# A change to a kernel

A Trainium2 kernel in raw Bass for eight cores. Each change is traced through the code before it is run; then its result is given, and at the end why.

## The inputs

From the reference program:

~~~python
kernel_name = 'mk_prb_d1_jaxref_4096_d99dc6'
def setup_inputs(seed: int = 0):
    np.random.seed(seed)
    _w = jnp.asarray
    def _L0_attn_setup():
        import jax, jax.numpy as jnp
        import numpy as np
        import math
        NUM_HEADS = 32
        HEAD_DIM = 128
        HIDDEN = NUM_HEADS * HEAD_DIM
        BATCH = 2
        SEQ = 2048
        def _alibi_slopes(n_heads):
            closest_pow2 = 2 ** math.floor(math.log2(n_heads))
            base = 2.0 ** (-2.0 ** (-(math.log2(closest_pow2) - 3)))
            slopes = [base ** i for i in range(1, closest_pow2 + 1)]
            if closest_pow2 != n_heads:
                extra_base = 2.0 ** (-2.0 ** (-(math.log2(2 * closest_pow2) - 3)))
                n_extra = min(closest_pow2, n_heads - closest_pow2)
                slopes += [extra_base ** i for i in range(1, 2 * n_extra + 1, 2)]
            return jnp.asarray(slopes, dtype=jnp.float32)
        key = jax.random.key(seed)
        k1, k2, k3, k4 = jax.random.split(key, 4)
        hidden_states = jax.random.normal(k1, (BATCH, SEQ, HIDDEN), dtype=jnp.float32)
        Wq = jax.random.normal(k2, (HIDDEN, HIDDEN), dtype=jnp.float32) * 0.02
        Wkv = jax.random.normal(k3, (HIDDEN, 2 * HEAD_DIM), dtype=jnp.float32) * 0.02
        Wo = jax.random.normal(k4, (HIDDEN, HIDDEN), dtype=jnp.float32) * 0.02
        return {'hidden_states': hidden_states, 'Wq': Wq, 'Wkv': Wkv, 'Wo': Wo}
    _L0_attn_in = _L0_attn_setup()
    def _L0_ffn_setup():
        import jax, jax.numpy as jnp
        import numpy as np
        BLOCK = 32
        key = jax.random.key(seed)
        k1, k2, k3 = jax.random.split(key, 3)
        B, S, I, O = (2, 2048, 4096, 4096)
        A = jax.random.normal(k1, (B, S, I), dtype=jnp.float32)
        w_q = jax.random.randint(k2, (O, I), 0, 255, dtype=jnp.int32)
        scales = jax.random.uniform(k3, (O, I // BLOCK), dtype=jnp.float32) * 0.05
        return {'A': A, 'w_q': w_q, 'scales': scales}
    _L0_ffn_in = _L0_ffn_setup()
    _d = {
        "L0_attn_hidden_states": _L0_attn_in["hidden_states"],
        "L0_attn_Wq": _L0_attn_in["Wq"],
        "L0_attn_Wkv": _L0_attn_in["Wkv"],
        "L0_attn_Wo": _L0_attn_in["Wo"],
        "L0_ffn_w_q": _L0_ffn_in["w_q"],
        "L0_ffn_scales": _L0_ffn_in["scales"],
    }
    _x0 = _d["L0_attn_hidden_states"]
    _d["L0_attn_hidden_states"] = jax.random.normal(jax.random.fold_in(jax.random.key(seed), 1), (4, 2048, 4096), dtype=_x0.dtype)
    del _x0
    return _d
~~~

## The kernel

This version passes the check below. Parts that the changes do not touch are left out, as marked.

~~~python
import math
from contextlib import ExitStack
import numpy as np
import concourse.bass as bass
import concourse.mybir as mybir
from concourse.bass_utils import run_bass_kernel_spmd
F32 = mybir.dt.float32
BF16 = mybir.dt.bfloat16
I32 = mybir.dt.int32
AF = mybir.ActivationFunctionType
ALU = mybir.AluOpType
B, S, D = 4, 2048, 4096
NH, HD = 32, 128
NT = 16
ATT_SCALE = 1.0 / math.sqrt(HD)
RING = 5
UPFRONT = 4
ESLOTS = 8
LAG = 2
SPAN_MAX = 54.0
UNDERFLOW = 104.0
def _alibi_slopes(n_heads):
    cp2 = 2 ** math.floor(math.log2(n_heads))
    base = 2.0 ** (-2.0 ** (-(math.log2(cp2) - 3)))
    slopes = [base ** i for i in range(1, cp2 + 1)]
    if cp2 != n_heads:
        eb = 2.0 ** (-2.0 ** (-(math.log2(2 * cp2) - 3)))
        ne = min(cp2, n_heads - cp2)
        slopes += [eb ** i for i in range(1, 2 * ne + 1, 2)]
    return np.asarray(slopes, dtype=np.float64)
SLOPES = _alibi_slopes(NH)
def chrono_q(half, j):
    return 2 * j + half
def chrono_k(half, kb):
    return 2 * kb + half if kb < 8 else (2 * (kb - 8) - 1 + half) % NT
def perm_chrono_blocks(half):
    return [chrono_k(half, kb) for kb in range(NT)]
# ... lines 38 to 49 left out
    units, tiles, segs = [], [], []
    n_mask = 0
# ... lines 52 to 92 left out
UNITS, TILES, SEGS = attention_plan()
NTILES = len(TILES)
NSEG = len(SEGS)
def build_bias(half):
    out = np.zeros((128, NSEG), dtype=np.float64)
    p = np.arange(128, dtype=np.float64)
    for n, (h, r, kb, a, b) in enumerate(SEGS):
        w = q_tile_blocks(h)
        j0 = 4 * r + a // w * w
        shift = chrono_q(half, j0) * 128 + (2 * (w - 1) + 1) * 64 - 0.5
        ck = chrono_k(half, kb)
        if ck > chrono_q(half, 4 * r + b - 1):
            out[:, n] = -30000.0
        else:
            out[:, n] = SLOPES[h] * (ck * 128 + p - shift)
    return out.astype(np.float32)
def build_masks():
    return np.triu(np.ones((128, 128), dtype=np.float32))
SEMS = ("xld00", "xld01", "xld10", "xld11", "xld20", "xld21", "bias", "masks", "ident", "wkv", "panel2", "ring0", "ring1", "ring2", "ring3", "ring4",
        "xt0", "xt1", "sc0", "sc1", "sc2", "out0", "out1",
        "ones", "eps", "bn", "std", "rcp", "xn", "xtr", "xev", "kvmm", "kvev", "vtr", "vtev",
        "q0mm", "q0ev", "qmm", "qev", "smm", "exp", "mask", "av", "rec", "norm", "deq", "fmm", "omm", "oev")
def build_nc():
    nc = bass.Bass("TRN2", target_bir_lowering=False)
    x_d = nc.dram_tensor("x", [S, D], F32, kind="ExternalInput").ap()
    xt_d = nc.dram_tensor("xt", [D, 1024], F32, kind="ExternalInput").ap()
    wq_d = nc.dram_tensor("wq", [NH, 128, D], F32, kind="ExternalInput").ap()
    wkv_d = nc.dram_tensor("wkv", [128, 2 * D], F32, kind="ExternalInput").ap()
    wo_d = nc.dram_tensor("wo", [32, 128, D], F32, kind="ExternalInput").ap()
    wqi_d = nc.dram_tensor("wqi", [32, 128, D], I32, kind="ExternalInput").ap()
    scales_d = nc.dram_tensor("scales", [32, 128, 128], F32, kind="ExternalInput").ap()
    ident_d = nc.dram_tensor("ident", [128, 128], F32, kind="ExternalInput").ap()
    masks_d = nc.dram_tensor("masks", [128, 128], F32, kind="ExternalInput").ap()
    bias_d = nc.dram_tensor("bias", [128, NSEG], F32, kind="ExternalInput").ap()
    out_d = nc.dram_tensor("out", [D, 1024], F32, kind="ExternalOutput").ap()
    with ExitStack() as stk:
        en = stk.enter_context
        sem = {k: en(nc.semaphore(k)) for k in SEMS}
        xnt = en(nc.sbuf_tensor("xnt", [128, 32 * 1024], BF16))
        kt = en(nc.sbuf_tensor("kt", [128, NT * 128], BF16))
        vt = en(nc.sbuf_tensor("vt", [128, NT * 128], BF16))
        ident = en(nc.sbuf_tensor("ident_s", [128, 128], BF16))
        ones = en(nc.sbuf_tensor("ones_s", [128, 128], BF16))
        masks = en(nc.sbuf_tensor("masks_s", [128, 128], BF16))
        bias = en(nc.sbuf_tensor("bias_s", [128, NSEG], F32))
        scl = en(nc.sbuf_tensor("scl", [128, 3 * 128], F32))
        ring = [en(nc.sbuf_tensor(f"ring{i}_s", [128, D], BF16)) for i in range(2)]
        st1 = ExitStack()
        en1 = st1.enter_context
        en1(nc.sbuf_tensor("qat_first", [128, UPFRONT * 1024], BF16))
        xn_tm = en1(nc.sbuf_tensor("xn_tm", [128, 2 * 2048], BF16))
        xnt_o = en1(nc.sbuf_tensor("xnt_o", [128, 2 * 32 * 256], BF16))
        wkv = en1(nc.sbuf_tensor("wkv_s", [128, 2 * D], BF16))
        xblk = en1(nc.sbuf_tensor("xblk", [128, 3 * D], F32))
        vtmp = en1(nc.sbuf_tensor("vtmp", [128, 256], BF16))
        lnst = en1(nc.sbuf_tensor("lnst", [128, 2 * 48], F32))
        lnag = en1(nc.sbuf_tensor("lnag", [128, 4], F32))
        lnsd = en1(nc.sbuf_tensor("lnsd", [128, 4], F32))
        eps = en1(nc.sbuf_tensor("eps_s", [128, 1], F32))
        psA_tr = en1(nc.psum_tensor("psA_tr", [128, 2048], BF16))
        psA_k = en1(nc.psum_tensor("psA_k", [128, 512], F32))
        psA_v = en1(nc.psum_tensor("psA_v", [128, 512], F32))
        psA_vt = en1(nc.psum_tensor("psA_vt", [128, 1024], BF16))
        st1.close()
        qat = en(nc.sbuf_tensor("qat", [128, NH * 1024], BF16))
        ring += [en(nc.sbuf_tensor(f"ring{i}_s", [128, D], BF16)) for i in range(2, RING)]
        st2 = ExitStack()
        en2 = st2.enter_context
        expb = en2(nc.sbuf_tensor("expb", [128, ESLOTS * 512], BF16))
        recb = en2(nc.sbuf_tensor("recb", [128, 512], F32))
        ps_sc = en2(nc.psum_tensor("ps_sc", [128, 1024], F32))
        ps_av = en2(nc.psum_tensor("ps_av", [128, 1024], F32))
        ps_sum = en2(nc.psum_tensor("ps_sum", [128, 1024], F32))
        ps_q = en2(nc.psum_tensor("ps_q", [128, 1024], F32))
        st2.close()
        xt = en(nc.sbuf_tensor("xt_s", [128, 2 * 1024], F32))
        outst = en(nc.sbuf_tensor("outst", [128, 2 * 1024], F32))
        ps_o = en(nc.psum_tensor("ps_o", [128, 4 * 1024], F32))
        def panel_source(n):
            if n < 32:
                return wq_d[n]
            return (wqi_d if n % 2 == 0 else wo_d)[(n - 32) // 2]
        def ring_slot(n):
            return n if n < 2 else (n - 3) % RING
        def ring_landed(n):
            if n == 2:
                return sem["panel2"], 16
            k = ring_slot(n)
            return sem[f"ring{k}"], 16 if n < 2 else ((n - 3) // RING + 1 + (k < 2)) * 16
        def panel(n):
            return xnt_o[:, 8192:8192 + D] if n == 2 else ring[ring_slot(n)][:]
        stage_jobs = {
# ... lines 185 to 217 left out
        q0_jobs = [j for j in all_jobs if j[0] == "q"]
        kv_order = [j[1] for j in all_jobs if j[0] == "kv"]
        assert kv_order == [j[1] for j in all_jobs if j[0] == "vt"]
        def q0_count(h):
            return max(n for n, j in enumerate(q0_jobs) if j[1] == h) + 1
        def sync_program(e):
            for t in range(NT):
                for f in range(2):
                    if t >= 3:
                        e.wait_ge(sem["xn"], 2 * (t - 3) + f + 1)
                    e.dma_start(out=xblk[:, t % 3 * D + f * 2048:t % 3 * D + (f + 1) * 2048],
                                in_=x_d[t * 128:(t + 1) * 128, f * 2048:(f + 1) * 2048]).then_inc(
                                    sem[f"xld{t % 3}{f}"], 16)
            e.dma_start(out=bias[:], in_=bias_d).then_inc(sem["bias"], 16)
            for ob in range(3):
                e.dma_start(out=scl[:, ob * 128:(ob + 1) * 128], in_=scales_d[ob]).then_inc(sem[f"sc{ob}"], 16)
            e.wait_ge(sem["norm"], 64)
            e.wait_ge(sem["av"], NTILES)
            for ob in range(2):
                e.dma_start(out=xt[:, ob * 1024:(ob + 1) * 1024],
                            in_=xt_d[ob * 128:(ob + 1) * 128, :]).then_inc(sem[f"xt{ob}"], 16)
            for ob in range(32):
                e.wait_ge(sem["oev"], 2 * ob + 2)
                b = ob % 2
                e.dma_start(out=out_d[ob * 128:(ob + 1) * 128, :],
                            in_=outst[:, b * 1024:(b + 1) * 1024]).then_inc(sem[f"out{b}"], 16)
                if ob + 3 < 32:
                    e.wait_ge(sem["deq"], ob + 1)
                    e.dma_start(out=scl[:, ob % 3 * 128:(ob % 3 + 1) * 128],
                                in_=scales_d[ob + 3]).then_inc(sem[f"sc{ob % 3}"], 16)
                if ob + 2 < 32:
                    e.dma_start(out=xt[:, b * 1024:(b + 1) * 1024],
                                in_=xt_d[(ob + 2) * 128:(ob + 3) * 128, :]).then_inc(sem[f"xt{b}"], 16)
            for b in range(2):
                e.wait_ge(sem[f"out{b}"], 16 * 16)
        def gpsimd_program(e):
            e.memset(eps[:], 1e-5).then_inc(sem["eps"], 1)
            e.memset(ones[:], 1.0).then_inc(sem["ones"], 1)
            e.dma_start(out=ident[:], in_=ident_d).then_inc(sem["ident"], 16)
            e.wait_ge(sem["xld11"], 16)
            e.dma_start(out=panel(0), in_=panel_source(0)).then_inc(sem["ring0"], 16)
            e.wait_ge(sem["xld01"], 2 * 16)
            e.dma_start(out=panel(1), in_=panel_source(1)).then_inc(sem["ring1"], 16)
            e.wait_ge(sem["xld21"], 2 * 16)
            e.dma_start(out=panel(2), in_=panel_source(2)).then_inc(sem["panel2"], 16)
            e.wait_ge(sem["q0mm"], q0_count(0))
            e.dma_start(out=panel(3), in_=panel_source(3)).then_inc(ring_landed(3)[0], 16)
            e.wait_ge(sem["xld21"], 3 * 16)
            e.dma_start(out=wkv[:], in_=wkv_d).then_inc(sem["wkv"], 16)
            e.dma_start(out=masks[:], in_=masks_d).then_inc(sem["masks"], 16)
            e.wait_ge(sem["xld01"], 5 * 16)
            for n in range(4, 96):
                if n == 4:
                    e.wait_ge(sem["q0mm"], q0_count(1))
                elif n == 5:
                    e.wait_ge(sem["xn"], 32)
                elif n >= 8:
                    m = n - RING
                    if m < UPFRONT:
                        e.wait_ge(sem["q0mm"], q0_count(m))
                    elif m < 32:
                        e.wait_ge(sem["qmm"], 2 * (m - UPFRONT + 1))
                    elif m % 2 == 0:
                        e.wait_ge(sem["fmm"], (m - 32) // 2 + 1)
                    else:
                        e.wait_ge(sem["omm"], 2 * ((m - 32) // 2 + 1))
                e.dma_start(out=panel(n), in_=panel_source(n)).then_inc(ring_landed(n)[0], 16)
        def vector_program(e):
            def statistics(t, c0, c1):
                b3, b2 = t % 3, t % 2
                if c0 == 0:
                    if t >= 2:
                        e.wait_ge(sem["rcp"], t - 1)
                for c in range(c0, c1):
                    if c % 4 == 0:
                        e.wait_ge(sem[f"xld{b3}{c // 4}"], (t // 3 + 1) * 16)
                    ins = e.bn_stats(lnst[:, b2 * 48 + c * 6:b2 * 48 + (c + 1) * 6],
                                     xblk[:, b3 * D + c * 512:b3 * D + (c + 1) * 512])
                if c1 == 8:
                    ins.then_inc(sem["bn"], 1)
                    e.wait_ge(sem["bn"], 2 * t + 1)
                    if t >= 2:
                        e.wait_ge(sem["xn"], 2 * (t - 1))
                    e.bn_aggr(lnag[:, 2 * b2:2 * b2 + 2], lnst[:, b2 * 48:(b2 + 1) * 48]).then_inc(sem["bn"], 1)
# ... lines 302 to 304 left out
            def apply(t):
                e.wait_ge(sem["rcp"], t + 1)
                for f in range(2):
                    hb = 2 * t + f
                    if hb >= 2:
                        e.wait_ge(sem["xtr"], 2 * (hb - 1))
                    e.tensor_scalar(xn_tm[:, f * 2048:(f + 1) * 2048],
                                    xblk[:, t % 3 * D + f * 2048:t % 3 * D + (f + 1) * 2048],
                                    lnag[:, t % 2 * 2:t % 2 * 2 + 1], lnsd[:, 2 + t % 2:3 + t % 2],
                                    ALU.subtract, ALU.mult).then_inc(sem["xn"], 1)
# ... lines 315 to 326 left out
            def reciprocal_part(u, k):
                b = u % 2
                if k == 0:
                    e.wait_ge(sem["av"], UNITS[u]["last"] + 1)
                    if u >= 1:
                        e.wait_ge(sem["norm"], u)
                e.reciprocal(recb[:, k * 128:(k + 1) * 128],
                             ps_sum[:, b * 512 + k * 128:b * 512 + (k + 1) * 128]).then_inc(sem["rec"], 1)
            def normalize(u):
                b, c0 = u % 2, UNITS[u]["h"] * 1024 + UNITS[u]["r"] * 512
                e.wait_ge(sem["rec"], 4 * (u + 1))
                e.tensor_tensor(qat[:, c0:c0 + 512], ps_av[:, b * 512:(b + 1) * 512], recb[:],
                                ALU.mult).then_inc(sem["norm"], 1)
            def mask_tile(t):
                e.wait_ge(sem["exp"], t["T"] + 1)
                c0 = t["T"] % ESLOTS * 512 + t["diag"] * 128
                e.tensor_tensor(expb[:, c0:c0 + 128], expb[:, c0:c0 + 128], masks[:],
                                ALU.mult).then_inc(sem["mask"], 1)
            def dequant(ob):
                n = 32 + 2 * ob
                e.wait_ge(*ring_landed(n))
                e.wait_ge(sem[f"sc{ob % 3}"], (ob // 3 + 1) * 16)
                w = panel(n).rearrange("p (t c) -> p t c", c=128)
                s = bass.AP(scl, ob % 3 * 128, [[3 * 128, 128], [0, 32], [1, 128]])
                e.scalar_tensor_tensor(w, w, 128.0, s, ALU.subtract, ALU.mult).then_inc(sem["deq"], 1)
            e.wait_ge(sem["masks"], 16)
            for unit in UNITS:
                u = unit["u"]
                masked = [t for t in TILES[unit["first"]:unit["last"] + 1] if t["diag"] is not None]
                done = 0 if u >= 1 else 5
                for t in masked:
                    while done < min(t["T"] - unit["first"] - LAG, 5):
                        if done < 4:
                            reciprocal_part(u - 1, done)
                        else:
                            normalize(u - 1)
                        done += 1
                    mask_tile(t)
                while done < 5:
                    if done < 4:
                        reciprocal_part(u - 1, done)
                    else:
                        normalize(u - 1)
                    done += 1
                if u in (61, 63):
                    dequant((u - 61) // 2)
            for k in range(4):
                reciprocal_part(63, k)
            normalize(63)
            for ob in range(32):
                b = ob % 2
                e.wait_ge(sem[f"xt{b}"], (ob // 2 + 1) * 16)
                if ob >= 2:
                    e.wait_ge(sem[f"out{b}"], (ob // 2) * 16)
                for c in range(2):
                    e.wait_ge(sem["omm"], 2 * ob + c + 1)
                    p0 = (ob % 4) * 1024 + c * 512
                    e.tensor_tensor(outst[:, b * 1024 + c * 512:b * 1024 + (c + 1) * 512], ps_o[:, p0:p0 + 512],
                                    xt[:, b * 1024 + c * 512:b * 1024 + (c + 1) * 512],
                                    ALU.add).then_inc(sem["oev"], 1)
                if ob + 2 < 32:
                    dequant(ob + 2)
        def scalar_program(e):
            def kv_evac(pair):
                i = kv_order.index(pair)
                e.wait_ge(sem["kvmm"], i + 1)
                e.copy(kt[:, pair * 256:(pair + 1) * 256], psA_k[:, 0:256])
                if i >= 1:
                    e.wait_ge(sem["vtr"], i)
                e.copy(vtmp[:], psA_v[:, 0:256]).then_inc(sem["kvev"], 1)
            def v_evac(pair):
                e.wait_ge(sem["vtr"], kv_order.index(pair) + 1)
                e.copy(vt[:, pair * 256:(pair + 1) * 256], psA_vt[:, 0:256]).then_inc(sem["vtev"], 1)
            def root(t):
                e.wait_ge(sem["bn"], 2 * t + 2)
# ... lines 402 to 407 left out
                e.wait_ge(sem["q0mm"], n + 1)
                e.mul(qat[:, h * 1024 + pair * 256:h * 1024 + (pair + pairs) * 256],
                      ps_q[:, n % 2 * 512:n % 2 * 512 + pairs * 256], ATT_SCALE).then_inc(sem["q0ev"], 1)
            def stage_evacs(t, g):
                for job, _, after in stage_share(t, g):
                    if after == job_matmuls(job):
                        if job[0] == "kv":
                            kv_evac(job[1])
                        elif job[0] == "vt":
                            v_evac(job[1])
                        else:
                            q0_evac(job)
# ... lines 420 to 424 left out
                    e.wait_ge(sem["q0mm"], q0_count(2))
# ... lines 426 to 441 left out
            def q_evac(n):
                e.wait_ge(sem["qmm"], n + 1)
                h, c = UPFRONT + n // 2, n % 2
                e.mul(qat[:, h * 1024 + c * 512:h * 1024 + (c + 1) * 512], ps_q[:, c * 512:(c + 1) * 512],
                      ATT_SCALE).then_inc(sem["qev"], 1)
            e.wait_ge(sem["bias"], 16)
            for t in TILES:
                T = t["T"]
                e.wait_ge(sem["smm"], T + 1)
                if T >= ESLOTS:
                    e.wait_ge(sem["av"], T + 1 - ESLOTS)
                for a, b, col in t["segs"]:
                    ins = e.activation(expb[:, T % ESLOTS * 512 + a * 128:T % ESLOTS * 512 + b * 128],
                                       ps_sc[:, T % 2 * 512 + a * 128:T % 2 * 512 + b * 128], AF.Exp,
                                       bias=bias[:, col:col + 1])
                ins.then_inc(sem["exp"], 1)
                for n in q_done_after(T):
                    q_evac(n)
        first_tile = [min(t["T"] for t in TILES if t["h"] == h) for h in range(NH)]
        spare = [sum(0.259 + 0.107 * (b - a) for a, b, _ in t["segs"]) * 1.8 - 0.162 * (t["hi"] - t["lo"])
                 for t in TILES]
        q_done = [0]
        for t in TILES:
            T, h = t["T"], t["h"]
            even = 64 * (NH - UPFRONT) * sum(max(v, 0) for v in spare[:T + 1]) / sum(max(v, 0) for v in spare)
            due = 64 * (NH - UPFRONT)
            if h + 1 < NH:
                part = (T + 1 - first_tile[h]) / (first_tile[h + 1] - first_tile[h])
                due = 64 * max(h + 1 - UPFRONT + part, 0)
            q_done.append(int(min(max(even, due), 64 * (NH - UPFRONT))))
        def q_share(T):
            return range(q_done[T], q_done[T + 1])
        def q_done_after(T):
            return [m // 32 for m in q_share(T) if m % 32 == 31]
        def tensor_program(e):
            def x_transpose(t, g):
                gid = t * 4 + g
                e.wait_ge(sem["xn"], 2 * t + g // 2 + 1)
                if gid >= 2:
                    e.wait_ge(sem["xev"], gid - 1)
                for i in range(8):
                    c0 = (g * 8 + i) * 128
                    ins = e.transpose(psA_tr[:, g % 2 * 1024 + i * 128:g % 2 * 1024 + (i + 1) * 128],
                                      xn_tm[:, c0:c0 + 128], ident[:])
                ins.then_inc(sem["xtr"], 1)
            def kv_project(pair, a, b):
                if a == 0:
# ... lines 489 to 510 left out
                        e.wait_ge(sem["q0ev"], n - 1)
# ... lines 512 to 516 left out
                    ins.then_inc(sem["q0mm"], 1)
            def stage_matmuls(t, g):
                for job, a, b in stage_share(t, g):
                    if job[0] == "kv":
                        kv_project(job[1], a, b)
                    elif job[0] == "vt":
                        v_transpose(job[1])
                    else:
                        q0_project(job, a, b)
            def v_transpose(pair):
# ... lines 527 to 530 left out
                for i in range(2):
                    ins = e.transpose(psA_vt[:, i * 128:(i + 1) * 128], vtmp[:, i * 128:(i + 1) * 128], ident[:])
                ins.then_inc(sem["vtr"], 1)
            e.wait_ge(sem["ident"], 16)
            for t in range(NT):
# ... lines 536 to 540 left out
            def q_matmuls(share):
                for m in share:
                    n, dt = m // 32, m % 32
                    h, c = UPFRONT + n // 2, n % 2
                    if dt == 0:
                        if c == 0:
                            e.wait_ge(*ring_landed(h))
                        if n >= 2:
                            e.wait_ge(sem["qev"], n - 1)
                        else:
                            e.wait_ge(sem["q0ev"], len(q0_jobs))
                    ins = e.matmul(ps_q[:, c * 512:(c + 1) * 512], panel(h)[:, dt * 128:(dt + 1) * 128],
                                   xnt[:, dt * 1024 + c * 512:dt * 1024 + (c + 1) * 512],
                                   start=(dt == 0), stop=(dt == 31))
                    if dt == 31:
                        ins.then_inc(sem["qmm"], 1)
            def scores(t):
                T, h, r = t["T"], t["h"], t["r"]
                if T == UNITS[t["u"]]["first"]:
                    if h < UPFRONT:
                        e.wait_ge(sem["q0ev"], len(q0_jobs))
                    else:
                        e.wait_ge(sem["qev"], 2 * (h - UPFRONT) + r + 1)
                if T >= 2:
                    e.wait_ge(sem["exp"], T - 1)
                q0 = h * 1024 + r * 512
                e.matmul(ps_sc[:, T % 2 * 512 + t["lo"] * 128:T % 2 * 512 + t["hi"] * 128],
                         kt[:, t["kb"] * 128:(t["kb"] + 1) * 128],
                         qat[:, q0 + t["lo"] * 128:q0 + t["hi"] * 128],
                         start=True, stop=True).then_inc(sem["smm"], 1)
            def weighted_sum(t):
                T, u = t["T"], t["u"]
                b = u % 2
                first, last = T == UNITS[u]["first"], T == UNITS[u]["last"]
                e.wait_ge(sem["exp"], T + 1)
                if t["diag"] is not None:
                    e.wait_ge(sem["mask"], t["n_mask"])
                if first and u >= 2:
                    e.wait_ge(sem["norm"], u - 1)
                for ps, lhsT in ((ps_av, vt[:, t["kb"] * 128:(t["kb"] + 1) * 128]), (ps_sum, ones[:])):
                    for i, (lo, hi) in enumerate(t["runs"]):
                        ins = e.matmul(ps[:, b * 512 + lo * 128:b * 512 + hi * 128], lhsT,
                                       expb[:, T % ESLOTS * 512 + lo * 128:T % ESLOTS * 512 + hi * 128],
                                       start=(first and i == 0), stop=(last and i == len(t["runs"]) - 1))
                ins.then_inc(sem["av"], 1)
            e.wait_ge(sem["vtev"], 8)
            e.wait_ge(sem["ones"], 1)
            for T in range(NTILES + LAG):
                if T < NTILES:
                    scores(TILES[T])
                    q_matmuls(q_share(T))
                if T >= LAG:
                    weighted_sum(TILES[T - LAG])
            for ob in range(32):
                nf, no = 32 + 2 * ob, 33 + 2 * ob
                p0 = (ob % 4) * 1024
                e.wait_ge(sem["deq"], ob + 1)
                if ob == 0:
                    e.wait_ge(sem["exp"], NTILES)
                elif ob < 4:
                    e.wait_ge(sem["qev"], 2 * (NH - UPFRONT))
                    e.wait_ge(sem["norm"], 64)
                else:
                    e.wait_ge(sem["oev"], 2 * (ob - 3))
                for dt in range(32):
                    for c in range(2):
                        ins = e.matmul(ps_o[:, p0 + c * 512:p0 + (c + 1) * 512],
                                       panel(nf)[:, dt * 128:(dt + 1) * 128],
                                       xnt[:, dt * 1024 + c * 512:dt * 1024 + (c + 1) * 512],
                                       start=(dt == 0), stop=False)
                ins.then_inc(sem["fmm"], 1)
                e.wait_ge(*ring_landed(no))
                e.wait_ge(sem["norm"], 64)
                for h in range(NH):
                    for c in range(2):
                        ins = e.matmul(ps_o[:, p0 + c * 512:p0 + (c + 1) * 512],
                                       panel(no)[:, h * 128:(h + 1) * 128],
                                       qat[:, h * 1024 + c * 512:h * 1024 + (c + 1) * 512],
                                       start=False, stop=(h == NH - 1))
                        if h == NH - 1:
                            ins.then_inc(sem["omm"], 1)
        with nc.Block() as block:
            block.sync(sync_program)
# ... lines 624 to 672 left out
~~~

## The check

Each version is built for the chip and then run in the instruction-level simulator with its race detector on. The run must end, and the outputs must be finite and agree with the reference within bounds. A version can fail by a data race, a semaphore race, a deadlock, NaN or inf, wrong values, a read of memory that it has not written, or a refusal by the build. The simulator fills memory that was never written with NaN and refuses most reads of bytes that still belong to an earlier tile. The race detector takes semaphore waits and drains, with what follows from them, as order. Queue order serves between TensorE's matmuls and transposes, except in the row-tile case below; on another engine it does not order a compute instruction's write after an earlier compute instruction's read, whatever the distance. It also counts as data races, when nothing orders them, two engines on one PSUM bank and 32-partition quadrant, reads included; two matmuls from different row tiles of one tiling mode into one bank and quadrant; and two Pool instructions in which different Q7 cores both read or both write the same 16 partitions, the cores being counted from each operand's start partition. A wait on an engine's compute instruction covers its earlier compute instructions. Most reads of SBUF or PSUM bytes last written under another tensor's name are refused, padding included.

## Change 1, to the kernel above

~~~diff
--- before.py
+++ after.py
@@ -16,9 +16,10 @@
 RING = 5
 UPFRONT = 4
 ESLOTS = 8
-LAG = 2
+LAG = 3
 SPAN_MAX = 54.0
 UNDERFLOW = 104.0
+VECTOR_SUMS = (32, 63)
 def _alibi_slopes(n_heads):
     cp2 = 2 ** math.floor(math.log2(n_heads))
     base = 2.0 ** (-2.0 ** (-(math.log2(cp2) - 3)))
@@ -93,6 +94,55 @@
 UNITS, TILES, SEGS = attention_plan()
 NTILES = len(TILES)
 NSEG = len(SEGS)
+def summed_by_vector(u):
+    return VECTOR_SUMS[0] <= u < VECTOR_SUMS[1]
+def fill_plan():
+    n_panels = NH - UPFRONT + 32
+    need, own = [], []
+    for t in TILES:
+        unit = UNITS[t["u"]]
+        blocks, length = t["hi"] - t["lo"], unit["last"] + 1 - unit["first"]
+        scalar = sum(0.26 + 0.107 * (b - a) for a, b, _ in t["segs"])
+        vector = (0.22 if t["diag"] is not None else 0.0) + 4.4 / length
+        if summed_by_vector(t["u"]):
+            vector += 0.06 + 0.135 * blocks + 1.8 / length
+        need.append(max(scalar, vector))
+        own.append((2 if summed_by_vector(t["u"]) else 3) * 0.054 * blocks)
+    lo, hi = 0.0, 10.0
+    for _ in range(60):
+        k = (lo + hi) / 2
+        if sum(max(k * n - o, 0.0) for n, o in zip(need, own)) < n_panels * 64 * 0.218:
+            lo = k
+        else:
+            hi = k
+    even = [0.0]
+    for n, o in zip(need, own):
+        even.append(even[-1] + max(hi * n - o, 0.0))
+    even = [v * n_panels * 64 / even[-1] for v in even]
+    first_tile = [min(t["T"] for t in TILES if t["h"] == h) for h in range(NH)]
+    def end(i):
+        return next(T for T in range(NTILES) if even[T + 1] >= min(64 * (i + 1), n_panels * 64) - 0.5)
+    order, n_q, n_f = [], 0, 0
+    for i in range(n_panels):
+        q_left = NH - UPFRONT - n_q
+        due = any(end(min(i + 1 + k, n_panels - 1)) > first_tile[UPFRONT + n_q + k] - 3 for k in range(q_left))
+        if n_f == 32 or (q_left and due):
+            order.append(("q", UPFRONT + n_q))
+            n_q += 1
+        else:
+            order.append(("f", n_f))
+            n_f += 1
+    bounds = [(0, 0)] + [(first_tile[h] - 2, 64 * (order.index(("q", h)) + 1)) for h in range(UPFRONT, NH)]
+    done = []
+    for T in range(NTILES + 1):
+        v = even[T]
+        for (t0, v0), (t1, v1) in zip(bounds, bounds[1:]):
+            if t0 <= T and v0 <= v1:
+                v = max(v, min(v0 + (v1 - v0) * (T - t0) / (t1 - t0), v1))
+        done.append(max(int(v), done[-1] if done else 0))
+    done[-1] = n_panels * 64
+    return order, done
+FILL, FILL_DONE = fill_plan()
 def build_bias(half):
     out = np.zeros((128, NSEG), dtype=np.float64)
     p = np.arange(128, dtype=np.float64)
@@ -109,9 +159,10 @@
 def build_masks():
     return np.triu(np.ones((128, 128), dtype=np.float32))
 SEMS = ("xld00", "xld01", "xld10", "xld11", "xld20", "xld21", "bias", "masks", "ident", "wkv", "panel2", "ring0", "ring1", "ring2", "ring3", "ring4",
-        "xt0", "xt1", "sc0", "sc1", "sc2", "out0", "out1",
+        "xt0", "xt1", "xr0", "xr1", "fst0", "fst1", "sc0", "sc1", "sc2", "out0", "out1",
         "ones", "eps", "bn", "std", "rcp", "xn", "xtr", "xev", "kvmm", "kvev", "vtr", "vtev",
-        "q0mm", "q0ev", "qmm", "qev", "smm", "exp", "mask", "av", "rec", "norm", "deq", "fmm", "omm", "oev")
+        "q0mm", "q0ev", "fill", "qev", "fev", "smm", "exp", "mask", "acc", "merge", "high", "low", "usum", "av", "rec", "norm", "deq", "omm",
+        "oev")
 def build_nc():
     nc = bass.Bass("TRN2", target_bir_lowering=False)
     x_d = nc.dram_tensor("x", [S, D], F32, kind="ExternalInput").ap()
@@ -124,6 +175,7 @@
     ident_d = nc.dram_tensor("ident", [128, 128], F32, kind="ExternalInput").ap()
     masks_d = nc.dram_tensor("masks", [128, 128], F32, kind="ExternalInput").ap()
     bias_d = nc.dram_tensor("bias", [128, NSEG], F32, kind="ExternalInput").ap()
+    part_d = nc.dram_tensor("part", [D, 1024], F32, kind="Internal").ap()
     out_d = nc.dram_tensor("out", [D, 1024], F32, kind="ExternalOutput").ap()
     with ExitStack() as stk:
         en = stk.enter_context
@@ -160,6 +212,10 @@
         en2 = st2.enter_context
         expb = en2(nc.sbuf_tensor("expb", [128, ESLOTS * 512], BF16))
         recb = en2(nc.sbuf_tensor("recb", [128, 512], F32))
+        acc = en2(nc.sbuf_tensor("acc", [128, 2 * 512], F32))
+        acc_hl = en2(nc.sbuf_tensor("acc_hl", [128, 2 * 512], BF16))
+        xtf = en2(nc.sbuf_tensor("xtf", [128, 2 * 512], F32))
+        fst = en2(nc.sbuf_tensor("fst", [128, 2 * 512], F32))
         ps_sc = en2(nc.psum_tensor("ps_sc", [128, 1024], F32))
         ps_av = en2(nc.psum_tensor("ps_av", [128, 1024], F32))
         ps_sum = en2(nc.psum_tensor("ps_sum", [128, 1024], F32))
@@ -168,10 +224,10 @@
         xt = en(nc.sbuf_tensor("xt_s", [128, 2 * 1024], F32))
         outst = en(nc.sbuf_tensor("outst", [128, 2 * 1024], F32))
         ps_o = en(nc.psum_tensor("ps_o", [128, 4 * 1024], F32))
+        PANELS = [("q", h) for h in range(UPFRONT)] + FILL + [("o", ob) for ob in range(32)]
         def panel_source(n):
-            if n < 32:
-                return wq_d[n]
-            return (wqi_d if n % 2 == 0 else wo_d)[(n - 32) // 2]
+            kind, i = PANELS[n]
+            return {"q": wq_d, "f": wqi_d, "o": wo_d}[kind][i]
         def ring_slot(n):
             return n if n < 2 else (n - 3) % RING
         def ring_landed(n):
@@ -220,6 +276,20 @@
         assert kv_order == [j[1] for j in all_jobs if j[0] == "vt"]
         def q0_count(h):
             return max(n for n, j in enumerate(q0_jobs) if j[1] == h) + 1
+        def fill_share(T):
+            return range(FILL_DONE[T], FILL_DONE[T + 1]) if T < NTILES else range(0)
+        def chunks_done(T):
+            return [m // 32 for m in fill_share(T) if m % 32 == 31]
+        def chunks_before(kind, n):
+            return sum(FILL[k // 2][0] == kind for k in range(n))
+        def chunk_tile(n):
+            return next(T for T in range(NTILES) if FILL_DONE[T + 1] > 32 * n)
+        quarter_tile = {(ob, part): max(chunk_tile(2 * FILL.index(("f", ob))) - 8 + part, 0)
+                        for ob in range(32) for part in range(4)}
+        def dequant_parts(T):
+            return [k for k in sorted(quarter_tile) if quarter_tile[k] == T]
+        n_added = {t["T"]: k for k, t in enumerate(t for t in TILES if summed_by_vector(t["u"]))}
+        n_summed = {u: u - VECTOR_SUMS[0] for u in range(*VECTOR_SUMS)}
         def sync_program(e):
             for t in range(NT):
                 for f in range(2):
@@ -231,23 +301,37 @@
             e.dma_start(out=bias[:], in_=bias_d).then_inc(sem["bias"], 16)
             for ob in range(3):
                 e.dma_start(out=scl[:, ob * 128:(ob + 1) * 128], in_=scales_d[ob]).then_inc(sem[f"sc{ob}"], 16)
+            for n in range(2):
+                e.dma_start(out=xtf[:, n * 512:(n + 1) * 512],
+                            in_=xt_d[0:128, n * 512:(n + 1) * 512]).then_inc(sem[f"xt{n}"], 16)
+            for n in range(64):
+                ob, c = n // 2, n % 2
+                e.wait_ge(sem["fev"], n + 1)
+                e.dma_start(out=part_d[ob * 128:(ob + 1) * 128, c * 512:(c + 1) * 512],
+                            in_=fst[:, c * 512:(c + 1) * 512]).then_inc(sem[f"fst{c}"], 16)
+                if ob + 1 < 32:
+                    e.dma_start(out=xtf[:, c * 512:(c + 1) * 512],
+                                in_=xt_d[(ob + 1) * 128:(ob + 2) * 128, c * 512:(c + 1) * 512]).then_inc(
+                                    sem[f"xt{c}"], 16)
+                if c == 1 and ob + 3 < 32:
+                    e.wait_ge(sem["deq"], 4 * (ob + 1))
+                    e.dma_start(out=scl[:, ob % 3 * 128:(ob % 3 + 1) * 128],
+                                in_=scales_d[ob + 3]).then_inc(sem[f"sc{ob % 3}"], 16)
+            for c in range(2):
+                e.wait_ge(sem[f"fst{c}"], 32 * 16)
             e.wait_ge(sem["norm"], 64)
             e.wait_ge(sem["av"], NTILES)
             for ob in range(2):
                 e.dma_start(out=xt[:, ob * 1024:(ob + 1) * 1024],
-                            in_=xt_d[ob * 128:(ob + 1) * 128, :]).then_inc(sem[f"xt{ob}"], 16)
+                            in_=part_d[ob * 128:(ob + 1) * 128, :]).then_inc(sem[f"xr{ob}"], 16)
             for ob in range(32):
                 e.wait_ge(sem["oev"], 2 * ob + 2)
                 b = ob % 2
                 e.dma_start(out=out_d[ob * 128:(ob + 1) * 128, :],
                             in_=outst[:, b * 1024:(b + 1) * 1024]).then_inc(sem[f"out{b}"], 16)
-                if ob + 3 < 32:
-                    e.wait_ge(sem["deq"], ob + 1)
-                    e.dma_start(out=scl[:, ob % 3 * 128:(ob % 3 + 1) * 128],
-                                in_=scales_d[ob + 3]).then_inc(sem[f"sc{ob % 3}"], 16)
                 if ob + 2 < 32:
                     e.dma_start(out=xt[:, b * 1024:(b + 1) * 1024],
-                                in_=xt_d[(ob + 2) * 128:(ob + 3) * 128, :]).then_inc(sem[f"xt{b}"], 16)
+                                in_=part_d[(ob + 2) * 128:(ob + 3) * 128, :]).then_inc(sem[f"xr{b}"], 16)
             for b in range(2):
                 e.wait_ge(sem[f"out{b}"], 16 * 16)
         def gpsimd_program(e):
@@ -275,12 +359,10 @@
                     m = n - RING
                     if m < UPFRONT:
                         e.wait_ge(sem["q0mm"], q0_count(m))
-                    elif m < 32:
-                        e.wait_ge(sem["qmm"], 2 * (m - UPFRONT + 1))
-                    elif m % 2 == 0:
-                        e.wait_ge(sem["fmm"], (m - 32) // 2 + 1)
+                    elif m < UPFRONT + len(FILL):
+                        e.wait_ge(sem["fill"], 2 * (m - UPFRONT + 1))
                     else:
-                        e.wait_ge(sem["omm"], 2 * ((m - 32) // 2 + 1))
+                        e.wait_ge(sem["omm"], 2 * (m - UPFRONT - len(FILL) + 1))
                 e.dma_start(out=panel(n), in_=panel_source(n)).then_inc(ring_landed(n)[0], 16)
         def vector_program(e):
             def statistics(t, c0, c1):
@@ -324,10 +406,38 @@
                 apply(t)
                 if t + 1 < NT:
                     statistics(t + 1, 4, 8)
+            def accumulate(t):
+                k, i = n_added[t["T"]], t["T"] - UNITS[t["u"]]["first"]
+                a0, s0, lo, hi = i % 2 * 512, t["T"] % ESLOTS * 512, t["lo"] * 128, t["hi"] * 128
+                e.wait_ge(sem["exp"], t["T"] + 1)
+                if t["diag"] is not None:
+                    e.wait_ge(sem["mask"], t["n_mask"])
+                if i < 2:
+                    if k >= 2:
+                        e.wait_ge(sem["merge"], n_summed[t["u"]])
+                        e.wait_ge(sem["low"], n_summed[t["u"]])
+                    e.tensor_copy(acc[:, a0:a0 + 512], expb[:, s0:s0 + 512]).then_inc(sem["acc"], 1)
+                else:
+                    e.wait_ge(sem["acc"], k - 1)
+                    e.tensor_tensor(acc[:, a0 + lo:a0 + hi], acc[:, a0 + lo:a0 + hi], expb[:, s0 + lo:s0 + hi],
+                                    ALU.add).then_inc(sem["acc"], 1)
+            def merge(u):
+                e.wait_ge(sem["acc"], n_added[UNITS[u]["last"]] + 1)
+                e.tensor_tensor(acc[:, 0:512], acc[:, 0:512], acc[:, 512:1024], ALU.add).then_inc(sem["merge"], 1)
+            def split(u):
+                e.wait_ge(sem["merge"], n_summed[u] + 1)
+                if n_summed[u] >= 1:
+                    e.wait_ge(sem["usum"], n_summed[u])
+                e.tensor_copy(acc_hl[:, 0:512], acc[:, 0:512]).then_inc(sem["high"], 1)
+                e.wait_ge(sem["high"], n_summed[u] + 1)
+                e.tensor_tensor(acc_hl[:, 512:1024], acc[:, 0:512], acc_hl[:, 0:512],
+                                ALU.subtract).then_inc(sem["low"], 1)
             def reciprocal_part(u, k):
                 b = u % 2
                 if k == 0:
                     e.wait_ge(sem["av"], UNITS[u]["last"] + 1)
+                    if summed_by_vector(u):
+                        e.wait_ge(sem["usum"], n_summed[u] + 1)
                     if u >= 1:
                         e.wait_ge(sem["norm"], u)
                 e.reciprocal(recb[:, k * 128:(k + 1) * 128],
@@ -342,40 +452,55 @@
                 c0 = t["T"] % ESLOTS * 512 + t["diag"] * 128
                 e.tensor_tensor(expb[:, c0:c0 + 128], expb[:, c0:c0 + 128], masks[:],
                                 ALU.mult).then_inc(sem["mask"], 1)
-            def dequant(ob):
-                n = 32 + 2 * ob
-                e.wait_ge(*ring_landed(n))
-                e.wait_ge(sem[f"sc{ob % 3}"], (ob // 3 + 1) * 16)
-                w = panel(n).rearrange("p (t c) -> p t c", c=128)
-                s = bass.AP(scl, ob % 3 * 128, [[3 * 128, 128], [0, 32], [1, 128]])
+            def dequant(ob, part):
+                n = PANELS.index(("f", ob))
+                if part == 0:
+                    e.wait_ge(*ring_landed(n))
+                    e.wait_ge(sem[f"sc{ob % 3}"], (ob // 3 + 1) * 16)
+                w = panel(n).rearrange("p (t c) -> p t c", c=128)[:, part * 8:(part + 1) * 8, :]
+                s = bass.AP(scl, ob % 3 * 128, [[3 * 128, 128], [0, 8], [1, 128]])
                 e.scalar_tensor_tensor(w, w, 128.0, s, ALU.subtract, ALU.mult).then_inc(sem["deq"], 1)
+            def fill_evac(n):
+                k, b = chunks_before("f", n), n % 2
+                e.wait_ge(sem["fill"], n + 1)
+                e.wait_ge(sem[f"xt{b}"], (k // 2 + 1) * 16)
+                if k >= 2:
+                    e.wait_ge(sem[f"fst{b}"], (k // 2) * 16)
+                e.tensor_tensor(fst[:, b * 512:(b + 1) * 512], ps_q[:, b * 512:(b + 1) * 512],
+                                xtf[:, b * 512:(b + 1) * 512], ALU.add).then_inc(sem["fev"], 1)
+            def finish_units(T):
+                for u in range(64):
+                    after = T - UNITS[u]["last"]
+                    if summed_by_vector(u):
+                        if after == 1:
+                            merge(u)
+                        elif after == 2:
+                            split(u)
+                        elif after in (6, 7):
+                            reciprocal_part(u, 2 * (after - 6))
+                            reciprocal_part(u, 2 * (after - 6) + 1)
+                        elif after == 8:
+                            normalize(u)
+                    elif LAG < after <= LAG + 4:
+                        reciprocal_part(u, after - LAG - 1)
+                    elif after == LAG + 5:
+                        normalize(u)
             e.wait_ge(sem["masks"], 16)
-            for unit in UNITS:
-                u = unit["u"]
-                masked = [t for t in TILES[unit["first"]:unit["last"] + 1] if t["diag"] is not None]
-                done = 0 if u >= 1 else 5
-                for t in masked:
-                    while done < min(t["T"] - unit["first"] - LAG, 5):
-                        if done < 4:
-                            reciprocal_part(u - 1, done)
-                        else:
-                            normalize(u - 1)
-                        done += 1
-                    mask_tile(t)
-                while done < 5:
-                    if done < 4:
-                        reciprocal_part(u - 1, done)
-                    else:
-                        normalize(u - 1)
-                    done += 1
-                if u in (61, 63):
-                    dequant((u - 61) // 2)
-            for k in range(4):
-                reciprocal_part(63, k)
-            normalize(63)
+            for T in range(NTILES + LAG + 6):
+                if T < NTILES and TILES[T]["diag"] is not None:
+                    mask_tile(TILES[T])
+                if 1 <= T <= NTILES and summed_by_vector(TILES[T - 1]["u"]):
+                    accumulate(TILES[T - 1])
+                finish_units(T)
+                if T >= 1:
+                    for n in chunks_done(T - 1):
+                        if FILL[n // 2][0] == "f":
+                            fill_evac(n)
+                for ob, part in dequant_parts(T):
+                    dequant(ob, part)
             for ob in range(32):
                 b = ob % 2
-                e.wait_ge(sem[f"xt{b}"], (ob // 2 + 1) * 16)
+                e.wait_ge(sem[f"xr{b}"], (ob // 2 + 1) * 16)
                 if ob >= 2:
                     e.wait_ge(sem[f"out{b}"], (ob // 2) * 16)
                 for c in range(2):
@@ -384,8 +509,6 @@
                     e.tensor_tensor(outst[:, b * 1024 + c * 512:b * 1024 + (c + 1) * 512], ps_o[:, p0:p0 + 512],
                                     xt[:, b * 1024 + c * 512:b * 1024 + (c + 1) * 512],
                                     ALU.add).then_inc(sem["oev"], 1)
-                if ob + 2 < 32:
-                    dequant(ob + 2)
         def scalar_program(e):
             def kv_evac(pair):
                 i = kv_order.index(pair)
@@ -440,8 +563,8 @@
             for g in range(8):
                 stage_evacs(NT + g // 4, g % 4)
             def q_evac(n):
-                e.wait_ge(sem["qmm"], n + 1)
-                h, c = UPFRONT + n // 2, n % 2
+                h, c = FILL[n // 2][1], n % 2
+                e.wait_ge(sem["fill"], n + 1)
                 e.mul(qat[:, h * 1024 + c * 512:h * 1024 + (c + 1) * 512], ps_q[:, c * 512:(c + 1) * 512],
                       ATT_SCALE).then_inc(sem["qev"], 1)
             e.wait_ge(sem["bias"], 16)
@@ -450,29 +573,16 @@
                 e.wait_ge(sem["smm"], T + 1)
                 if T >= ESLOTS:
                     e.wait_ge(sem["av"], T + 1 - ESLOTS)
+                    if summed_by_vector(TILES[T - ESLOTS]["u"]):
+                        e.wait_ge(sem["acc"], n_added[T - ESLOTS] + 1)
                 for a, b, col in t["segs"]:
                     ins = e.activation(expb[:, T % ESLOTS * 512 + a * 128:T % ESLOTS * 512 + b * 128],
                                        ps_sc[:, T % 2 * 512 + a * 128:T % 2 * 512 + b * 128], AF.Exp,
                                        bias=bias[:, col:col + 1])
                 ins.then_inc(sem["exp"], 1)
-                for n in q_done_after(T):
-                    q_evac(n)
-        first_tile = [min(t["T"] for t in TILES if t["h"] == h) for h in range(NH)]
-        spare = [sum(0.259 + 0.107 * (b - a) for a, b, _ in t["segs"]) * 1.8 - 0.162 * (t["hi"] - t["lo"])
-                 for t in TILES]
-        q_done = [0]
-        for t in TILES:
-            T, h = t["T"], t["h"]
-            even = 64 * (NH - UPFRONT) * sum(max(v, 0) for v in spare[:T + 1]) / sum(max(v, 0) for v in spare)
-            due = 64 * (NH - UPFRONT)
-            if h + 1 < NH:
-                part = (T + 1 - first_tile[h]) / (first_tile[h + 1] - first_tile[h])
-                due = 64 * max(h + 1 - UPFRONT + part, 0)
-            q_done.append(int(min(max(even, due), 64 * (NH - UPFRONT))))
-        def q_share(T):
-            return range(q_done[T], q_done[T + 1])
-        def q_done_after(T):
-            return [m // 32 for m in q_share(T) if m % 32 == 31]
+                for n in chunks_done(T):
+                    if FILL[n // 2][0] == "q":
+                        q_evac(n)
         def tensor_program(e):
             def x_transpose(t, g):
                 gid = t * 4 + g
@@ -538,22 +648,27 @@
                     stage_matmuls(t, g)
             for g in range(8):
                 stage_matmuls(NT + g // 4, g % 4)
-            def q_matmuls(share):
+            def fill_matmuls(share):
                 for m in share:
                     n, dt = m // 32, m % 32
-                    h, c = UPFRONT + n // 2, n % 2
+                    k, c = UPFRONT + n // 2, n % 2
+                    kind, i = FILL[n // 2]
                     if dt == 0:
-                        if c == 0:
-                            e.wait_ge(*ring_landed(h))
-                        if n >= 2:
-                            e.wait_ge(sem["qev"], n - 1)
+                        if c == 0 and kind == "q":
+                            e.wait_ge(*ring_landed(k))
+                        elif c == 0:
+                            e.wait_ge(sem["deq"], 4 * (i + 1))
+                        if n < 2:
+                            e.wait_ge(sem["q0ev"], len(q0_jobs))
+                        elif FILL[n // 2 - 1][0] == "q":
+                            e.wait_ge(sem["qev"], chunks_before("q", n - 1))
                         else:
-                            e.wait_ge(sem["q0ev"], len(q0_jobs))
-                    ins = e.matmul(ps_q[:, c * 512:(c + 1) * 512], panel(h)[:, dt * 128:(dt + 1) * 128],
+                            e.wait_ge(sem["fev"], chunks_before("f", n - 1))
+                    ins = e.matmul(ps_q[:, c * 512:(c + 1) * 512], panel(k)[:, dt * 128:(dt + 1) * 128],
                                    xnt[:, dt * 1024 + c * 512:dt * 1024 + (c + 1) * 512],
                                    start=(dt == 0), stop=(dt == 31))
                     if dt == 31:
-                        ins.then_inc(sem["qmm"], 1)
+                        ins.then_inc(sem["fill"], 1)
             def scores(t):
                 T, h, r = t["T"], t["h"], t["r"]
                 if T == UNITS[t["u"]]["first"]:
@@ -577,46 +692,54 @@
                     e.wait_ge(sem["mask"], t["n_mask"])
                 if first and u >= 2:
                     e.wait_ge(sem["norm"], u - 1)
-                for ps, lhsT in ((ps_av, vt[:, t["kb"] * 128:(t["kb"] + 1) * 128]), (ps_sum, ones[:])):
+                passes = [(ps_av, vt[:, t["kb"] * 128:(t["kb"] + 1) * 128])]
+                if not summed_by_vector(u):
+                    passes.append((ps_sum, ones[:]))
+                for ps, lhsT in passes:
                     for i, (lo, hi) in enumerate(t["runs"]):
                         ins = e.matmul(ps[:, b * 512 + lo * 128:b * 512 + hi * 128], lhsT,
                                        expb[:, T % ESLOTS * 512 + lo * 128:T % ESLOTS * 512 + hi * 128],
                                        start=(first and i == 0), stop=(last and i == len(t["runs"]) - 1))
                 ins.then_inc(sem["av"], 1)
+            def unit_sum(u):
+                b = u % 2
+                e.wait_ge(sem["low"], n_summed[u] + 1)
+                e.wait_ge(sem["norm"], u - 1)
+                for i in range(2):
+                    ins = e.matmul(ps_sum[:, b * 512:(b + 1) * 512], ones[:], acc_hl[:, i * 512:(i + 1) * 512],
+                                   start=(i == 0), stop=(i == 1))
+                ins.then_inc(sem["usum"], 1)
             e.wait_ge(sem["vtev"], 8)
             e.wait_ge(sem["ones"], 1)
             for T in range(NTILES + LAG):
                 if T < NTILES:
                     scores(TILES[T])
-                    q_matmuls(q_share(T))
+                    fill_matmuls(fill_share(T))
                 if T >= LAG:
                     weighted_sum(TILES[T - LAG])
+                for unit in UNITS:
+                    if summed_by_vector(unit["u"]) and T == unit["last"] + 5:
+                        unit_sum(unit["u"])
             for ob in range(32):
-                nf, no = 32 + 2 * ob, 33 + 2 * ob
-                p0 = (ob % 4) * 1024
-                e.wait_ge(sem["deq"], ob + 1)
+                n, p0 = UPFRONT + len(FILL) + ob, (ob % 4) * 1024
+                e.wait_ge(*ring_landed(n))
                 if ob == 0:
                     e.wait_ge(sem["exp"], NTILES)
+                    e.wait_ge(sem["norm"], 62)
                 elif ob < 4:
                     e.wait_ge(sem["qev"], 2 * (NH - UPFRONT))
+                    e.wait_ge(sem["fev"], 64)
                     e.wait_ge(sem["norm"], 64)
                 else:
                     e.wait_ge(sem["oev"], 2 * (ob - 3))
-                for dt in range(32):
+                for h in range(NH):
+                    if h == NH - 1:
+                        e.wait_ge(sem["norm"], 64)
                     for c in range(2):
                         ins = e.matmul(ps_o[:, p0 + c * 512:p0 + (c + 1) * 512],
-                                       panel(nf)[:, dt * 128:(dt + 1) * 128],
-                                       xnt[:, dt * 1024 + c * 512:dt * 1024 + (c + 1) * 512],
-                                       start=(dt == 0), stop=False)
-                ins.then_inc(sem["fmm"], 1)
-                e.wait_ge(*ring_landed(no))
-                e.wait_ge(sem["norm"], 64)
-                for h in range(NH):
-                    for c in range(2):
-                        ins = e.matmul(ps_o[:, p0 + c * 512:p0 + (c + 1) * 512],
-                                       panel(no)[:, h * 128:(h + 1) * 128],
+                                       panel(n)[:, h * 128:(h + 1) * 128],
                                        qat[:, h * 1024 + c * 512:h * 1024 + (c + 1) * 512],
-                                       start=False, stop=(h == NH - 1))
+                                       start=(h == 0), stop=(h == NH - 1))
                         if h == NH - 1:
                             ins.then_inc(sem["omm"], 1)
         with nc.Block() as block:
~~~

### Trace

1. The diff, in order.
 - `LAG` goes from 2 to 3. `VECTOR_SUMS` marks units 32..62, and `fill_plan` builds `FILL` (28 q and 32 f panels) and `FILL_DONE`.
 - Semaphores xr0/1, fst0/1, fill, fev, acc, merge, high, low and usum are added. qmm and fmm go.
 - DRAM `part` is added. SBUF `acc`, `acc_hl`, `xtf` and `fst` are added in the st2 region.
 - `PANELS` reorders the ring loads. The helper counts follow.
 - Sync: early `xtf` loads, 64 stores to `part_d`, scale reloads, and `xt` now read from `part_d`.
 - Pool: waits on fill and omm.
 - Vector: accumulate, merge, split, quarter dequant, fill_evac and a new schedule.
 - Scalar: q_evac by FILL, and an acc wait.
 - Tensor: fill_matmuls, unit_sum, and an output loop with o panels only.

2. Panel counts. UPFRONT + len(FILL) = 4 + 60 = 64, plus 32 o panels gives 96, matching `range(4, 96)`. For n=9, m=4 waits fill 2, the two chunks of panel 4. For n=69, m=64 waits omm 2. For n=95, m=90 waits omm 54, which is ob 26. These counts agree.

3. Can the f panels deadlock? `dequant` part 0 sits at Vector iteration `max(chunk_tile - 8, 0)` and waits for a ring load that, from n=8 on, needs panel n-5 consumed. Four panels of fill lie between, 256 matmuls. With 3840 matmuls spread over the tiles, that is normally far more than 8 tiles. PE at the chunk waits `deq` 4*(i+1), reached at iteration chunk_tile-5. Vector iteration T needs only exp of T, and PE issues scores(T) before the fill of T. The tile counts come from `attention_plan`, partly left out, but no printed line closes a cycle.

4. ps_q chunks alternate banks. Chunk n waits for chunk n-2's evacuation. `chunks_before("q", n-1)` counts q chunks 0..n-2 inclusive, so the last evacuation counted is n-2 itself when its panel is q. The fev branch is the same. For n=2 with FILL[0] of kind f, the wait is fev 1. PE and the reader of one bank are ordered.

5. Vector sums. `accumulate` for i=2 waits acc k-1, so tile k-2, the same half of `acc`, has finished. `merge` waits for the last add. `split` waits merge and the previous usum, and low waits high. The first writes of the next unit wait merge and low. `unit_sum` waits low and norm u-1, so unit u-2's reciprocals from that ps_sum bank are finished. Scalar's slot reuse waits acc of T-8 as well as av. These close. Whether the first two tiles of a unit cover all 512 columns rests on `attention_plan`, partly left out.

6. The output. `part_d` is re-read only after both fst semaphores reach 32*16 = 512, which is every store landed. `xt` is 8 KiB over `expb`, and `outst` is 8 KiB over recb (2), acc (4) and acc_hl (2). The first `xt` load waits norm 64 and av NTILES. The first `outst` write waits omm 1, which PE gives after norm 64. For PSUM, ob 0 takes banks 0-1 after the last exp, and ob 1 takes ps_av after norm 64. These close.

7. Which earlier bytes lie beneath the new st2 tensors? Offsets are taken from the start of `qat_first`, where `qat` also starts after `st1.close()`.
 - Stage 1: qat_first 0..8 KiB, xn_tm 8..16, xnt_o 16..48, wkv 48..64, xblk 64..112.
 - Later: qat 0..64, ring2..4 64..88, expb 88..96, recb 96..98, acc 98..102, acc_hl 102..104, xtf 104..108, fst 108..112.
 - One xblk block is D*4 = 16 KiB, so block 2 is 96..112 and its f=1 half is 104..112. Thus `xtf` lies on columns 2048..3071 of xblk block 2.
 Nothing outgrows stage 1, whose end lies beyond 112 KiB, so space is safe.

8. Who last uses block 2's second half? It is t = 2, 5, 8, 11 and 14. For t=14 sync loads it after xn reaches 2*11+1+1 = 24. Vector then reads it in `statistics(14, ...)` after waiting xld21 at (14//3+1)*16 = 80, and again in `apply(14)`, whose f=1 part raises xn to 30.

9. When is `xtf` first written? Sync issues `e.dma_start(out=xtf[:, n * 512:(n + 1) * 512], ...)` right after the bias and scale loads. Sync's last wait before that is in t=15, f=1: xn at 2*12+2 = 26. Bias and the three scale loads carry no wait. The first later wait is `fev` in the 64-trip loop, after both `xtf` loads.

10. Does xn 26 imply that block 2 is finished? It proves that apply(12) ended. Apply(14) comes after apply(13), at xn 29 and 30. The wait is therefore four increments short of the final reader. It also says nothing about the t=14 load having landed, since Vector waits for xld21 at 80 only after `apply(12)`.

11. Could the DMA queue supply the order? The Trainium skill's page on DMA says that two DMAs through one engine or queue are not ordered without waiting on the first's completion semaphore. So the xtf load and the t=14, f=1 load are unordered writes to the same bytes. Vector's reads of block 2 have no edge to the xtf write either: DMA xt0 and xt1 are waited on only in `fill_evac`, long afterwards. In the old code the early sync loads reached only `bias` and `scl`, allocated before st1, and `xt` waited for norm 64.

12. Do the other new tensors share this fault? `acc`, `acc_hl` and `fst` are written by Vector in the attention phase. PE scores follow its vtev wait, and Vector's first `fst` write waits fill, which follows q0ev and the staged transposes, so apply(15) is behind it. Only `xtf` is written early. Its two 512-column parts are 2 KiB each, both inside the live half.

13. Weighing. The `xtf` prefetch is unguarded on every schedule: it conflicts with the t=14 load of xblk and with Vector's statistics and apply of that block. If the prefetch lands before Vector reads, the read would also meet bytes under another name or wrong normalised rows, but the unordered write comes first. The forecast is a data race on SBUF between the early `xtf` DMA and block 2 of `xblk`.

Verdict before the run: it fails with a data race (chance of passing: 4 in 100).

### Result

The version failed with a data race.

~~~text
RaceCondition: Single-core race (core 0)
WRITE(xtf) without proper synchronization with prior op WRITE(xblk) that updates xld21 to 80, but this WRITE only waited on xld21 >= 64. Both are SDMA packets (numbered per (queue, engine) ring, over the whole run, in the order their producers registered them): prior is packets on HWDGE queue of SP (qSPDynamicHW) engines 0,1,2,3,4,5,6,7,8,9,10,11,12,13,14,15 (#29 on engine 0); current is packets on HWDGE queue of SP (qSPDynamicHW) engines 0,1,2,3,4,5,6,7,8,9,10,11,12,13,14,15 (#36 on engine 0): same ring (engine 0), but no packet from #29 up to (not including) #36 carries DMB or WB, and a bit  [cut]
Prior Instruction I-99 :  SP DMACopy out=[dt.float32@xblk_set+10240:[[12288, 128], [1, 2048]]] in=[dt.float32@x_set+7342080:[[4096, 128], [1, 2048]]] queue=qSPDynamicHW mode=Copy oob_is_err=True cce_op=AluOpType.bypass single_packet=False ant_dge_precooked=True  update:S[xld21]+=16
Current Instruction I-108 :  SP DMACopy out=[dt.float32@xtf_set:[[1024, 128], [1, 512]]] in=[dt.float32@xt_set:[[1024, 128], [1, 512]]] queue=qSPDynamicHW mode=Copy oob_is_err=True cce_op=AluOpType.bypass single_packet=False ant_dge_precooked=True  update:S[xt0]+=16
~~~

## Trying a fix

Steps 7 to 10 found this: I-108 writes `xtf` over I-99's `xblk` block 2, xld21 80, while only 64 was waited on. The repair needs xn 32. Separately, `accumulate` waits `low` before `split` is reached, at `after == 2`: a deadlock, cured by splitting at 1.

~~~diff
--- before.py
+++ after.py
@@ -302,4 +302,5 @@
             for ob in range(3):
                 e.dma_start(out=scl[:, ob * 128:(ob + 1) * 128], in_=scales_d[ob]).then_inc(sem[f"sc{ob}"], 16)
+            e.wait_ge(sem["xn"], 2 * NT)
             for n in range(2):
                 e.dma_start(out=xtf[:, n * 512:(n + 1) * 512],
@@ -475,5 +476,4 @@
                         if after == 1:
                             merge(u)
-                        elif after == 2:
                             split(u)
                         elif after in (6, 7):
~~~

Vector waits for xld21 80 before reading block 2, so xn 32 orders the landed load and every reader before `xtf`. No load that Vector needs for xn comes later on Sync. `split` now precedes the next unit's first `accumulate`; its usum wait concerns an earlier unit. What remains is the left-out plan: a second tile narrower than 512 columns would copy stale sums, and unusually dense fill could stall the dequant. Chance of passing: 77 in 100.

The patched version passed the check.

The run confirms that the detector is quiet and the run ends; the patched version was not run on a chip. The wait cures the race but is slightly late: "The repair needs xn 32" is false, since xn 30 ends `apply(14)`. The `split` hunk was not tested alone, so the deadlock stays unshown. "Stale sums" should read stale exponentials, from `expb`. Given up: the tile of distance between `merge` and `split`.

## Why change 1 failed

The rule is the Trainium skill's, on its DMA page: a DMA's write is not ordered after an earlier DMA's write, even on the same engine and queue, until the earlier one's completion has been waited for. On a chip `xt` rows could replace data before Vector reads it, or the late `xblk` load could overwrite `xtf`. Before the change, Sync's first load over stage 1 bytes waited for norm 64, and Pool's panel 5, over `xblk`, for xn 32.

The trace in hindsight. The forecast was right. Steps 7 to 11 decided it, and their sizes and counts recompute.

Step 5 is false at "These close". For unit 33's first tile, `accumulate` runs at T = last of unit 32 + 2 and waits low 1. `split(32)` gives it at `after == 2`, the same T, in `finish_units(T)`, which stands after `accumulate`. Vector would wait for its own later instruction: a second fault, a hang, which no run showed, since the race was reported first. The patched version lacks it: `split(u)` follows `merge(u)` at `after == 1`, an iteration before that `accumulate`.

Step 3 is false where it says that Vector iteration T needs only exp of T: `accumulate` also waits for merge and low, `reciprocal_part` for av and usum, and `fill_evac` for fill and for two DMA semaphores. Its "no printed line closes a cycle" is false too, since the printed waits of `accumulate` and `split` close the one above. Its iteration chunk_tile-5 also overlooks `max(..., 0)`, which puts the last quarter of an f panel with a chunk tile below 5 at iteration 0.

Steps 3 and 5 leaned on left-out `attention_plan`.

To carry over. When a new SBUF tensor is prefetched early over a closed stage's bytes, compute its byte range and check that the waits ahead of the prefetch cover the final load and the final read there. Where an engine waits on its own semaphore, check that the increment is issued earlier in its program.
